# A change to a kernel

A Trainium2 kernel in raw Bass for eight cores. Each change is traced through the code before it is run; then its result is given, and at the end why.

## The inputs

From the reference program:

~~~python
kernel_name = 'mk_decoder_postln_d2_seqx_r8_44b737'
~~~

The reference program's inputs, by name, type and shape, before any split over the cores:

~~~text
x: float32 [32, 64, 256]
ctx_1024: float32 [32, 64, 128]
mask_BxS2_bf1: bool [32, 64]
L0_attn_Wq: float32 [256, 256]
L0_attn_Wk: float32 [16, 256]
L0_attn_Wv: float32 [16, 256]
L0_attn_Wo: float32 [256, 256]
L0_xattn_Wq: float32 [256, 2048]
L0_xattn_Wk: float32 [128, 2048]
L0_xattn_Wv: float32 [128, 2048]
L0_xattn_Wo: float32 [2048, 256]
L0_xattn_gq: float32 [128]
L0_xattn_gk: float32 [128]
L0_ffn_w_gate: int8 [256, 1024]
L0_ffn_w_up: int8 [256, 1024]
L0_ffn_w_down: int8 [1024, 256]
L0_ffn_s_gate: float32 [1024]
L0_ffn_s_up: float32 [1024]
L0_ffn_s_down: float32 [256]
L1_attn_Wq_c: float32 [256, 64]
L1_attn_Wq_up: float32 [64, 2048]
L1_attn_Wk: float32 [256, 128]
L1_attn_Wv: float32 [256, 128]
L1_attn_W_comp: float32 [4096, 128]
L1_attn_q_norm_w: float32 [128]
L1_attn_k_norm_w: float32 [128]
L1_attn_sink: float32 [16]
L1_attn_Wg: float32 [4, 512, 256]
L1_attn_Wo: float32 [1024, 256]
L1_xattn_Wq: float32 [256, 2048]
L1_xattn_Wk: float32 [128, 1024]
L1_xattn_Wv: float32 [128, 1024]
L1_xattn_Wo: float32 [2048, 256]
L1_ffn_wq_gate: int32 [704, 256]
L1_ffn_s_gate: float32 [704]
L1_ffn_wq_up: int32 [704, 256]
L1_ffn_s_up: float32 [704]
L1_ffn_wq_down: int32 [256, 704]
L1_ffn_s_down: float32 [256]
~~~

## The kernel

This version passes the check below. Parts that the changes do not touch are left out, as marked.

~~~python
from contextlib import ExitStack
import concourse.bass as bass
from concourse import mybir
F32 = mybir.dt.float32
BF16 = mybir.dt.bfloat16
F32R = mybir.dt.float32r
I32 = mybir.dt.int32
I8 = mybir.dt.int8
U8 = mybir.dt.uint8
ALU = mybir.AluOpType
ACT = mybir.ActivationFunctionType
AX = mybir.AxisListType
NCORES = 8
P = 128
B, T, D = 32, 64, 256
CB = B // NCORES
CN = CB * T
NT = CN // P
KD = D // P
H, HD = 16, 128
NP = H // 2
NU = H // 4
KV = 8
NB = 4
W1 = T + NB
NEG = -1e30
LN_EPS = 1e-5
FF0 = 1024 // P
# ... lines 29 to 35 stand in the diff
    turned0, valued0 = (lambda p: [("vt0", p)] if p < NP else []), (lambda p: [("v0", p, j) for j in both])
    early = [("k0", i) for i in range(8)] + turned0(0) + turned0(1)
    for p in range(NP - 1):
        early += valued0(p) + turned0(p + 2)
# ... lines 40 to 50 stand in the diff
    for n, name in enumerate(steps):
        b = KEY_BANK[name] if name in KEY_BANK else threes[name] if name in threes else (0, 1, 7)[n % 3] if n < len(early) else n % 2
        uses[b] = uses.get(b, 0) + 1
# ... lines 54 to 59 stand in the diff
    def count(self, ins):
        ins.then_inc(self.sem, 1)
        self.n += 1
        return self.n
    def then(self, ins):
        self.eng.wait_ge(self.sem, self.count(ins))
def build(nc, a, out):
    ctx = ExitStack()
    step_no = {name: n for name, (n, _, _) in STEP_AT.items()}
    with ctx:
        def sb(name, shape, dt=F32):
            return ctx.enter_context(nc.sbuf_tensor(name, shape, dt))
        def sem(name):
            return ctx.enter_context(nc.semaphore(name))
# ... lines 74 to 77 left out
        def view(region, at, *shape):
            n = 1
            for s in shape:
                n *= s
            v = region[:, at:at + n]
            if len(shape) == 2:
                v = v.rearrange("p (a b) -> p a b", b=shape[1])
            if len(shape) == 3:
                v = v.rearrange("p (a b c) -> p a b c", b=shape[1], c=shape[2])
            return v
# ... lines 88 to 95 left out
        first = sb("first", [P, 800])
        early = sb("early", [P, 456])
        late = sb("late", [P, 828])
        Y = sb("Y", [P, NT, D])
        VT = sb("VT", [P, 2, 2 * CN])
        Eflat = sb("E", [P, 2 * 8 * W1])
        PT = sb("PT", [P, 1024])
        OT = sb("OT", [P, 2048])
        HL, HLr = two_types("HL", 2048)
        small = sb("small", [P, 640])
        identb = sb("identb", [P, P], BF16)
# ... lines 107 to 112 stand in the diff
        sinkneg = sb("sinkneg", [P, H])
        sinkexp = sb("sinkexp", [P, H])
        sink8 = sb("sink8", [P, NU, 8])
        sinkexp8 = sb("sinkexp8", [P, NU, 8])
        rq = sb("rq", [P, NU, 8])
        kss, krs0 = sb("kss", [P, NT, H]), sb("krs0", [P, NT, H])
        mx, sm, rs = sb("mx", [P, 8]), sb("sm", [P, 8]), sb("rs", [P, 8])
        cb = sb("cb", [P, 2, 8, NB + 1])
        csum, cinv = sb("csum", [P, 8]), sb("cinv", [P, 8])
        bst = sb("bst", [P, NT, 6])
# ... lines 123 to 129 stand in the diff
        keep, blockmask, cols = view(late, 0, T), view(late, 64, NB), view(late, 68, 40)
        cos1, sin1, turn1 = view(late, 108, T), view(late, 172, T)[0:64], view(late, 236, T)
        sd0, sd1, sinkB = view(late, 300, D), view(late, 556, D), view(late, 812, H)
# ... lines 133 to 138 left out
        x1v_w, x1o_w, x1k_w, up_w = view(S1, 0, KV, HD), view(S1, 1024, H, D), view(S1, 5120, KV, HD), view(S1, 6144, NU, 4, P)
        f1_f32, f1_tail = view(S1, 0, 4096), view(S1, 4096, D)
# ... lines 141 to 144 left out
        kraw, qT = view(S5, 0, NT, H, HD), view(S5, 0, H, CN)
# ... lines 146 to 154 left out
        qcT, keysT, vals = view(S7, 0, CN), view(S7, 256, CB, W1), view(S7, 528, CB, HD)
        l1t1, l1t2, l1k = (view(S7, 1040 + CN * j, CN) for j in range(3))
        rotA, rotB = view(S7, 1808, 2, 2 * CN), view(S7, 2832, 2, 2 * CN)
        keysS = view(S7, 5136, CB, W1)
        x1q_hi = view(S7r, 1040, KD, H * HD)
        ckv, ckt, kwB = view(S7, 3856, HD)[0:16], view(S7, 3984, HD)[0:16], view(S7, 4112, HD)[0:16]
# ... lines 161 to 169 stand in the diff
        E64 = Eflat[:, 0:2 * 8 * T].rearrange("p (r g k) -> p r g k", r=2, k=T)
        E = Eflat[:].rearrange("p (r g k) -> p r g k", r=2, k=W1)
# ... lines 172 to 174 left out
        f1_parts = ((f1g, f1_raw[0], slice(0, P), (slice(None), slice(0, FF1N))),
# ... lines 176 to 179 left out
        (d_x, d_first, d_early, d_a0, d_a0o, d_xv, d_xq, d_const, d_f0, d_l1, d_l1o, d_up, d_comp, d_x1, d_kw, d_x1q, d_f1, d_ck, d_out) = (
            sem("d_" + n) for n in ("x", "first", "early", "a0", "a0o", "xv", "xq", "const", "f0", "l1", "l1o", "up", "comp", "x1", "kw",
                                    "x1q", "f1", "ck", "out"))
        d_xk, d_xo = [sem(f"d_xk{i}") for i in range(2)], [sem(f"d_xo{i}") for i in range(2)]
        v_own, a_own, g_own = sem("v_own"), sem("a_own"), sem("g_own")
        const_v, const_g, const_a = sem("const_v"), sem("const_g"), sem("const_a")
        step_mm, step_free = sem("step_mm"), {b: sem(f"step_free{b}") for b in (0, 1, 4, 5, 7)}
        xt_psum, xt_ready = sem("xt_psum"), sem("xt_ready")
        y_done, y_read, ln_var, ln_log, ln_std, ln_done = (sem(n) for n in ("y_done", "y_read", "ln_var", "ln_log", "ln_std", "ln_done"))
        a0_w, a0_qmm, a0_kmm, a0_vmm, a0_q, a0_k, a0_vbd, a0_kbd = (
# ... lines 190 to 196 stand in the diff
        f_xhi, f_xlo, f_mm, f_silu, f_hid, f_hhi, f_hlo, f_down = (
            [sem(f"f{i}_{n}") for i in range(2)] for n in ("xhi", "xlo", "mm", "silu", "hid", "hhi", "hlo", "down"))
        (l_qcmm, l_qc, l_kmm, l_kcp, l_vmm, l_ckmm, l_cksum, l_ksq, l_ksum, l_kln, l_krs, l_keys, l_v, l_ckss, l_ckln, l_ckrs, l_ckv, l_ckT) = (
            sem("l_" + n) for n in ("qcmm", "qc", "kmm", "kcp", "vmm", "ckmm", "cksum", "ksq", "ksum", "kln", "krs", "keys", "v", "ckss", "ckln",
                                    "ckrs", "ckv", "ckT"))
        class Unit:
            s_done = s_free = z_ready = tanh = exp = cz = cexp = p_ready = t_done = pt_ready = v_done = ot_a = ot_v = o_done = None
        def unit(n, *more):
            U = Unit()
            U.s_done, U.s_free, U.exp, U.p_ready, U.t_done, U.pt_ready, U.o_done = (
                sem(f"{n}_{w}") for w in ("s_done", "s_free", "exp", "p_ready", "t_done", "pt_ready", "o_done"))
            return U, [sem(f"{n}_{w}") for w in more]
# ... lines 209 to 211 left out
        U4, _ = unit("xa1")
        def scale_bank(n):
            return (3, 7, 6)[n]
        def score_bank3(u):
            return 4 if u == 1 else 2
        def bank(i, n=512):
            return ps[:, i, 0:n]
        def step_bank(*step):
            return STEP_AT[step][1]
        def wait_copied(eng, *step):
            _, b, use = STEP_AT[step]
            eng.wait_ge(step_free[b], use)
# ... lines 224 to 226 left out
        def _(sp):
# ... lines 228 to 244 left out
            sp.wait_ge(step_mm, step_no["v0", NP - 1, 1] + 1)
# ... lines 246 to 249 left out
            sp.wait_ge(step_mm, step_no["q0", NP - 1] + 1)
            load(S2[:], a["x1_q"], d_x1q)
            sp.wait_ge(U1.s_done, NU)
# ... lines 253 to 255 left out
            sp.wait_ge(l_ckv, 1)
            for b in range(CB):
                sp.dma_start(vals[T:W1, b, :], ckv[NB * b:NB * b + NB, :]).then_inc(d_ck, 16)
            sp.wait_ge(step_mm, step_no["v1", NP - 1, 1] + 1)
# ... lines 260 to 268 left out
        def _(g):
            order = Order(g, g_own)
            g.memset(ones[:], 1.0).then_inc(const_g, 1)
# ... lines 272 to 277 stand in the diff
                g.tensor_tensor(kbd[:, b, :].rearrange("p (h k) -> p h k", k=T),
                                k0T[:, b * T:(b + 1) * T].unsqueeze(1).broadcast_to([P, 8, T]),
# ... lines 280 to 313 left out
        def _(pe):
            mm = pe.matmul
            issued = []
            def step(*name):
# ... lines 318 to 320 left out
                _, b, use = STEP_AT[name]
                if use >= 2:
                    pe.wait_ge(step_free[b], use - 1)
# ... lines 324 to 330 left out
            def cross_keys0(i):
# ... lines 332 to 337 left out
                mm(bank(b), ctxT[:, t * P:(t + 1) * P], xk_w[:, q * 512:(q + 1) * 512], start=True, stop=True).then_inc(step_mm, 1)
# ... lines 339 to 350 left out
            def values_out(vo, p, half, o_w, slot, shared):
                b = step(vo, p, half)
                wait_copied(pe, "vt" + vo[1], slot)
                for j in range(2):
                    for l in range(2):
                        s = 2 * half + j
                        x = VT[:, slot % 2, (p % 2 if shared else l) * CN + s * T:(p % 2 if shared else l) * CN + (s + 1) * T]
                        last = mm(ps[64 * l:64 * l + 64, b, j * D:(j + 1) * D], x, o_w[:, 2 * p + l, :], start=True, stop=True,
                                  skip_group_check=True)
                last.then_inc(step_mm, 1)
# ... lines 361 to 371 left out
            def turned1(gr):
                if gr == 0:
                    pe.wait_ge(d_x1, 16)
                values_turned("vt1", gr, x1v_w)
            def values1_pair(p):
                for half in range(2):
                    values_out("v1", p, half, x1o_w, p // 2, True)
# ... lines 379 to 383 left out
            def queries(name, i, w):
                b = step(name, i)
                for l in range(2):
                    h = 2 * i + l
                    for k in range(KD):
# ... lines 389 to 407 stand in the diff
                    mm(bank(b), identb[:], vmaskb[:].rearrange("p q t l k -> p (q t l k)"), start=True, stop=False, skip_group_check=True)
                for q in range(2):
# ... lines 410 to 428 left out
            def weigh_pairs(U, L, u):
                pe.wait_ge(U.pt_ready, u + 1)
                if u == 0:
                    pe.wait_ge(y_read, L + 1)
                for q in range(2):
                    for t in range(NT):
                        for j in range(2):
                            last = mm(ps[64 * j:64 * j + 64, 6, t * D:(t + 1) * D], PTx[:, u % 2, q, t, j * T:(j + 1) * T],
                                      VO[:, 2 * u + q, 2 * t + j, :], start=u == 0 and q == 0 and t == 0, stop=u == NU - 1 and q == 1,
                                      skip_group_check=True)
                last.then_inc(y_done if u == NU - 1 else U.o_done, 1)
# ... lines 440 to 466 left out
            for i in range(2):
                for k in range(KD):
                    last = mm(ps[:, 5, i * CN:(i + 1) * CN], a0q_w[:, k, i * P:(i + 1) * P], XT[:, k, :], start=k == 0, stop=k == 1,
                              skip_group_check=True)
# ... lines 471 to 508 left out
            wait_copied(pe, *max((n for n in STEPS[:STEPS.index(("q0", 0))] if step_bank(*n) == 7), key=STEPS.index))
# ... lines 510 to 513 left out
            def score1(u):
                for i in (2 * u, 2 * u + 1):
                    wait_copied(pe, "kt0", i)
                    wait_copied(pe, "q0", i)
# ... lines 518 to 520 left out
            for i in range(NP):
                queries("q0", i, xq_w)
# ... lines 523 to 529 stand in the diff
                    score1(1)
                    query_scales(0)
# ... lines 532 to 538 stand in the diff
                turn_pairs(U1, u)
                weigh_pairs(U1, 1, u - 1)
            weigh_pairs(U1, 1, NU - 1)
            turned1(0)
            turned1(1)
            values1_pair(0)
# ... lines 545 to 547 left out
            def ffn(i, weights):
# ... lines 549 to 554 left out
                for j in range(nj + 2):
# ... lines 556 to 566 left out
                    if j >= 2:
                        q, m = j - 2, sizes[j - 2]
                        pe.wait_ge(f_hhi[i], q + 1)
                        if q == 0:
                            pe.wait_ge(y_read, L + 1)
                        for n, (h, w) in enumerate(downs):
                            if h is h_lo:
                                pe.wait_ge(f_hlo[i], q + 1)
                            for t in range(NT):
                                last = mm(Yp[:, t, :], h[0:m, q % 2, t * P:(t + 1) * P], w[2][0:m, q, :],
                                          start=n == 0 and q == 0 and t == 0, stop=n == len(downs) - 1 and q == nj - 1,
                                          skip_group_check=True)
# ... lines 579 to 581 left out
            turned1(2)
            for p in (2, 3):
# ... lines 584 to 590 stand in the diff
                for j in range(2):
                    last = mm(ps[64 * j:64 * j + 64, 2, 0:CN], cq_w[:, k, :], XT[:, k, :], start=k == 0, stop=k == 1, skip_group_check=True)
            last.then_inc(l_qcmm, 1)
            for k in range(KD):
                last = mm(ps[:, 3, 0:CN], k1_w[:, k, :], XT[:, k, :], start=k == 0, stop=k == 1)
# ... lines 596 to 602 stand in the diff
                if u >= 2:
                    pe.wait_ge(U3.s_free, u)
# ... lines 605 to 614 left out
            def values3():
                for b in range(CB):
                    for k in range(KD):
                        last = mm(ps[0:64, 4, b * P:(b + 1) * P], XT[:, k, b * T:(b + 1) * T], v1_w[:, k, :], start=k == 0, stop=k == 1,
                                  skip_group_check=True)
                last.then_inc(l_vmm, 1)
                pe.wait_ge(l_ksq, 1)
                mm(ps[:, 2, 0:CN], ones[:], l1k, start=True, stop=True).then_inc(l_ksum, 1)
            def rope_pair(u):
                qr, qp = step("qr", u), step("qp", u)
                for a in range(2):
                    first = mm(ps[:, qr, a * CN:(a + 1) * CN], up_w[0:64, u, a, :], qcT[0:64, :], start=True, stop=True, skip_group_check=True)
                    second = mm(ps[:, qp, a * CN:(a + 1) * CN], up_w[64:P, u, a, :], qcT[64:P, :], start=True, stop=True, skip_group_check=True)
                first.then_inc(step_mm, 1)
                second.then_inc(step_mm, 1)
            def plain(u):
                qn = step("qn", u)
                for a in range(2):
                    last = mm(ps[:, qn, a * CN:(a + 1) * CN], up_w[0:64, u, 2 + a, :], qcT[0:64, :], start=True, stop=True, skip_group_check=True)
                last.then_inc(step_mm, 1)
# ... lines 635 to 664 stand in the diff
                    for h in range(4):
                        last = mm(ps[:, 7, half * CN:(half + 1) * CN], wg_w[:, 4 * u + h, half * P:(half + 1) * P], OTu[:, u % 2, :, h, :],
                                  start=h == 0, stop=h == 3, skip_group_check=True)
                last.then_inc(g_mm, 1)
            def project(u):
                pe.wait_ge(g_cp, u + 1)
                if u == 0:
                    pe.wait_ge(y_read, 4)
                for half in range(KD):
                    for t in range(NT):
# ... lines 675 to 684 stand in the diff
                    for t in range(NT):
# ... lines 686 to 698 stand in the diff
                        last = mm(o, vals[0:W1, 2 * t + j, :], PTl[0:W1, :, t, :, j * T:(j + 1) * T], start=True, stop=True,
                                  skip_group_check=True)
                last.then_inc(U3.v_done, 1)
                if u + 2 < NU:
# ... lines 703 to 752 left out
        def _(act):
            act_ = act.activation
            def step_copy(dst, step):
                n, b, _ = STEP_AT[step]
                act.wait_ge(step_mm, n + 1)
                act_(dst, bank(b), ACT.Copy).then_inc(step_free[b], 1)
            def xt_copy(n):
                act.wait_ge(xt_psum, n)
# ... lines 761 to 776 stand in the diff
                act_(e0[:, u % 2, :], e0[:, u % 2, :], ACT.Exp, scale=0.25).then_inc(U0.exp, 1)
            def raw_keys(i):
# ... lines 779 to 783 left out
            act_(q0T.rearrange("p a n -> p (a n)"), bank(5), ACT.Copy).then_inc(a0_q, 1)
# ... lines 785 to 790 left out
            for u in range(4):
# ... lines 792 to 794 left out
                act_(PT0, bank(3), ACT.Copy).then_inc(U0.pt_ready, 1)
                for p in (2 * u, 2 * u + 1):
                    if p < NP - 1:
                        values_copy("v0", p, 1)
                    if p + 2 < NP:
                        step_copy(VT[:, p % 2, :], ("vt0", p + 2))
                    if p == 2 * u and u + 2 < 4:
# ... lines 802 to 808 stand in the diff
                n, b, _ = STEP_AT["kt0", i]
                act.wait_ge(step_mm, n + 1)
                act_(kT0[:, 2 * i:2 * i + 2, :].rearrange("p h n -> p (h n)"), bank(b), ACT.Copy, scale=gqk_c).then_inc(step_free[b], 1)
# ... lines 812 to 814 left out
            ln_rstd(0)
            values_copy("v0", NP - 1, 1)
# ... lines 817 to 831 stand in the diff
                act_(E64[:, u % 2], E64[:, u % 2], ACT.Exp, scale=HD ** -0.5).then_inc(U.exp, 1)
            def turned_pairs(U, u):
                act.wait_ge(U.t_done, u + 1)
                if u >= 2:
                    act.wait_ge(U.o_done, u - 1)
                act_(PTx[:, u % 2].rearrange("p q t m -> p (q t m)"), bank(2 + u % 2), ACT.Copy).then_inc(U.pt_ready, 1)
# ... lines 838 to 850 stand in the diff
            for u in (2, 3):
                turned_pairs(U1, u)
            turned1(0)
            turned1(1)
# ... lines 855 to 858 left out
            def ffn(i, sg, xt_no, L):
# ... lines 860 to 864 left out
                act_(x_hi.rearrange("p k n -> p (k n)"), bank(7), ACT.Copy).then_inc(f_xhi[i], 1)
                for j in range(nj + 1):
                    if j < nj:
# ... lines 868 to 871 left out
                        act_(silu_b[0:m, j % 2, :], ps[0:m, 2 + j % 2, 0:CN], ACT.Silu, scale=sg[0:m, j:j + 1]).then_inc(f_silu[i], 1)
                    if j >= 1:
# ... lines 874 to 877 left out
                        act_(h_hi[0:m, (j - 1) % 2, :], silu_b[0:m, (j - 1) % 2, :], ACT.Copy).then_inc(f_hhi[i], 1)
                act.preload_act_table_set("natural_log_exp_and_others")
            ffn(0, sg0, 2, 2)
            turned1(2)
            ln_rstd(2)
            for step_ in (("v1", 2, 0), ("v1", 2, 1), ("v1", 3, 1)):
# ... lines 884 to 890 stand in the diff
                n, b, _ = STEP_AT["qn", u]
# ... lines 892 to 922 stand in the diff
                act_(sw, sw, ACT.Tanh, scale=1.0 / 50.0).then_inc(U3.tanh, 1)
                act.wait_ge(U3.tanh, u + 1)
                for q in range(2):
                    for l in range(2):
                        h = 4 * u + 2 * q + l
                        x = E[:, u % 2, 4 * q:4 * q + 4, 0:T].rearrange("p (t l) k -> p l t k", l=2)[:, l]
# ... lines 929 to 937 stand in the diff
                    act.wait_ge(U3.v_done, u)
                act_(PT[0:W1, :].rearrange("p (q m) -> p q m", q=2), ps[0:W1, 4:6, :], ACT.Copy).then_inc(U3.pt_ready, 1)
# ... lines 940 to 942 left out
                act_(OTu[:, u % 2, 1].rearrange("p h m -> p (h m)"), bank(1), ACT.Copy).then_inc(U3.ot_a, 1)
                if u + 2 < NU:
                    exp3(u + 2)
                if u == 0:
                    act.wait_ge(d_x1q, 16)
                    act.wait_ge(rope_done, NP)
                    act.wait_ge(d_ck, 16 * CB)
                cut = slice(512 * u, 512 * u + 512)
# ... lines 951 to 958 stand in the diff
                if k == 2:
                    ln_rstd(3)
            act.wait_ge(xt_psum, 4)
            act_(x_hi.rearrange("p k n -> p (k n)"), bank(7), ACT.Copy).then_inc(q1_xhi, 1)
            for i in range(NP):
                step_copy(qT[:, 2 * i:2 * i + 2, :].rearrange("p h n -> p (h n)"), ("q1", i))
# ... lines 965 to 968 left out
            def ffn1_high(u):
                if u == 0:
                    act.wait_ge(f1_int, 5)
                for w, src, p, at in f1_parts[u:u + 1]:
                    act_(w[0][(p,) + at], src, ACT.Copy).then_inc(f1_hi, 1)
# ... lines 974 to 983 left out
        def _(v):
            order = Order(v, v_own)
            tt, ts_, red = v.tensor_tensor, v.tensor_scalar, v.tensor_reduce
            def layer_norm(L, scale_row=None, beside=None):
                v.wait_ge(y_done, L + 1)
                if scale_row is None:
                    tt(Y[:], Yp, X[:], ALU.add).then_inc(y_read, 1)
                else:
                    tt(Y[:], Yp, scale_row.unsqueeze(1).broadcast_to([P, NT, D]), ALU.mult).then_inc(y_read, 1)
                v.wait_ge(y_read, L + 2)
# ... lines 994 to 1004 left out
                for t in range(NT):
                    ts_(X[:, t, :], Y[:, t, :], mv[:, t, 0:1], rstd[:, t:t + 1], ALU.subtract, ALU.mult).then_inc(ln_done, 1)
# ... lines 1007 to 1010 left out
                v.wait_ge(step_mm, step_no[step] + 1)
                return step_bank(*step)
# ... lines 1013 to 1022 stand in the diff
            v.wait_ge(a0_kmm, 1)
            v.tensor_copy(k0T, bank(2, CN)).then_inc(a0_k, 1)
            v.wait_ge(a0_vmm, 1)
            v.wait_ge(const_g, 2)
            for j in range(2):
                cp = v.tensor_copy(v0bd[64 * j:64 * j + 64, :, 16 * j:16 * j + 16],
# ... lines 1029 to 1031 left out
            cp.then_inc(a0_vbd, 1)
            def raw_keys(i):
                t, q = i % 2, i // 2
                b = step_wait(("k0", i))
                v.tensor_copy(kraw[:, t, 4 * q:4 * q + 4, :].rearrange("p h n -> p (h n)"), bank(b)).then_inc(step_free[b], 1)
            def key_sums(i):
                t, q = i % 2, i // 2
                v.wait_ge(k_sq, i + 1)
                red(kss[:, t, 4 * q:4 * q + 4], ksq[:, i, :].rearrange("p (h n) -> p h n", n=HD), AX.X, ALU.add).then_inc(k_red, 1)
# ... lines 1041 to 1055 left out
            def sinks():
                order.then(ts_(sinkneg[:], sinkB, 0.0, -1.0, ALU.max, ALU.mult))
                order.then(tt(sinkexp[:], sinkB, sinkneg[:], ALU.add))
                for t in range(NT):
                    pick_t = lambda x: x[:].rearrange("p u (q t l) -> p (u q) t l", q=2, t=NT)[:, :, t, :]
                    order.then(v.tensor_copy(pick_t(sink8), sinkB.rearrange("p (q l) -> p q l", l=2)))
                    cp = v.tensor_copy(pick_t(sinkexp8), sinkexp[:].rearrange("p (q l) -> p q l", l=2))
                    if t < NT - 1:
                        order.then(cp)
                cp.then_inc(const_v, 1)
# ... lines 1066 to 1083 left out
            for u in range(4):
# ... lines 1085 to 1098 left out
                v.tensor_copy(OT0[:, u % 2, :], bank(2, P)).then_inc(U0.ot_v, 1)
# ... lines 1100 to 1102 left out
            def turned_keys(i):
                b = step_wait(("kt0", i))
                v.tensor_scalar(kT0[:, 2 * i:2 * i + 2, :].rearrange("p h n -> p (h n)"), bank(b), gqk_c, None,
                                ALU.mult).then_inc(step_free[b], 1)
# ... lines 1107 to 1119 left out
            def softmax_scale(U, u):
                v.wait_ge(U.s_free, u + 1)
                tt(E64[:, u % 2], E64[:, u % 2], over(rq[:, u, :], T), ALU.mult).then_inc(U.z_ready, 1)
            def softmax_divide(U, u, masked=False):
# ... lines 1124 to 1126 left out
                order.then(v.reciprocal(rs[:], sm[:]))
                if masked:
                    by_tile = rs[:].rearrange("p (q t l) -> p q t l", q=2, t=NT)
                    order.then(tt(by_tile, by_tile, anykey[:].unsqueeze(1).unsqueeze(3).broadcast_to([P, 2, NT, 2]), ALU.mult))
                tt(e, e, over(rs[:], T), ALU.mult).then_inc(U.p_ready, 1)
            def query_scales(n):
# ... lines 1133 to 1140 stand in the diff
                v.wait_ge(r_rq, n + 1)
            for i in range(NP):
                b = step_wait(("q0", i))
                v.tensor_copy(qT[:, 2 * i:2 * i + 2, :].rearrange("p h n -> p (h n)"), bank(b)).then_inc(step_free[b], 1)
# ... lines 1145 to 1167 left out
            def ffn(i, su, xt_no):
# ... lines 1169 to 1173 left out
                for j in range(nj + 1):
# ... lines 1175 to 1179 left out
                    if j >= 1:
                        m = sizes[j - 1]
                        v.wait_ge(f_hhi[i], j)
                        tt(h_lo[0:m, (j - 1) % 2, :], silu_b[0:m, (j - 1) % 2, :], h_hi[0:m, (j - 1) % 2, :].bitcast(F32),
# ... lines 1184 to 1191 stand in the diff
            turnq = turn1.unsqueeze(1).broadcast_to([P, 2 * CB, T])
            r3 = lambda x: x.rearrange("p (b t) -> p b t", t=T)
# ... lines 1194 to 1196 left out
            order.then(tt(r3(l1t2[32:64, :]), r3(ps[0:32, 3, 0:CN]), sinb[0:32], ALU.mult))
            v.tensor_copy(l1t1[64:P, :], ps[64:P, 3, 0:CN]).then_inc(l_kcp, 1)
            order.then(tt(l1t1[0:64, :], l1t1[0:64, :], l1t2[0:64, :], ALU.add))
# ... lines 1200 to 1210 stand in the diff
                    tt(qT[rows, h:h + 2, :].rearrange("p h n -> p (h n)"), rotA[rows, u % 2, :], rotB[rows, u % 2, :],
                       ALU.add).then_inc(rope_done, 1)
            v.wait_ge(l_ckmm, 1)
            order.then(v.tensor_copy(ckt, ps[0:16, 5, 0:HD]))
# ... lines 1215 to 1224 left out
            v.scalar_tensor_tensor(out=ckv, in0=ckt, scalar=cks[:, 2:3], in1=kwB, op0=ALU.mult, op1=ALU.mult).then_inc(l_ckv, 1)
            rotate(1)
            v.wait_ge(l_krs, 1)
# ... lines 1228 to 1239 stand in the diff
            def out_copy3(u):
                v.wait_ge(U3.v_done, u + 1)
                if u >= 2:
                    v.wait_ge(U3.o_done, u - 1)
                v.tensor_copy(OTu[:, u % 2, 0].rearrange("p h m -> p (h m)"), bank(0)).then_inc(U3.ot_v, 1)
            def front3(u):
# ... lines 1246 to 1249 left out
                tt(e.rearrange("p (q g) k -> p q g k", q=2), ps[:, score_bank3(u):score_bank3(u) + 2, 0:4 * W1].rearrange("p q (g k) -> p q g k", k=W1),
                   rq[:, u, :].rearrange("p (q g) -> p q g", q=2).unsqueeze(3).broadcast_to([P, 2, 4, W1]), ALU.mult).then_inc(U3.s_free, 1)
# ... lines 1252 to 1276 left out
            def group_copy(u):
                v.wait_ge(g_mm, u + 1)
                if u >= 2:
                    v.wait_ge(U3.o_done, u - 1)
                v.tensor_copy(VT[:, u % 2, :], bank(7)).then_inc(g_cp, 1)
# ... lines 1282 to 1290 stand in the diff
                    group_copy(u - 1)
                if u + 1 < NU:
                    back3(u + 1)
                out_copy3(u)
                if u + 2 < NU:
# ... lines 1296 to 1300 left out
            tt(x_lo.rearrange("p k n -> p (k n)"), bank(7), x_hi.rearrange("p k n -> p (k n)").bitcast(F32), ALU.subtract).then_inc(q1_xlo, 1)
# ... lines 1302 to 1311 left out
def tables():
# ... lines 1313 to 1316 left out
    key = np.arange(T)
    seen = key[None, :] <= tok[:, None]
    th0 = (f(1.0) / f(10000.0) ** (np.arange(0, 8, 2, dtype=f) / f(8))).astype(f)
    fr0 = (np.arange(H, dtype=f)[:, None] * th0[None, :]).astype(f)
    part = np.arange(D) % 16
# ... lines 1322 to 1336 left out
def layouts(i):
    import numpy as np
    g = {k: np.asarray(v) for k, v in i.items()}
    straight = np.array([0, 2, 4, 6, 1, 3, 5, 7, 8, 10, 12, 14, 9, 11, 13, 15])
    partner = np.array([1, 3, 5, 7, 0, 2, 4, 6, 9, 11, 13, 15, 8, 10, 12, 14])
    heads = 16 * np.arange(H)[:, None]
    qT, kT = g["L0_attn_Wq"].T, g["L0_attn_Wk"].T
# ... lines 1344 to 1363 left out
    plain = np.stack([np.concatenate([up4[:, :, 1, a][..., 64:], up4[:, :, 0, a][..., 64:]], 2) for a in range(2)], 2)
# ... lines 1365 to 1404 left out
~~~

## The check

Each version is built for the chip and then run in the instruction-level simulator with its race detector on. The run must end, and the outputs must be finite and agree with the reference within bounds. A version can fail by a data race, a semaphore race, a deadlock, NaN or inf, wrong values, a read of memory that it has not written, or a refusal by the build. The simulator fills memory that was never written with NaN and refuses most reads of bytes that still belong to an earlier tile. The race detector takes semaphore waits and drains, with what follows from them, as order. Queue order serves between TensorE's matmuls and transposes, except in the row-tile case below; on another engine it does not order a compute instruction's write after an earlier compute instruction's read, whatever the distance. It also counts as data races, when nothing orders them, two engines on one PSUM bank and 32-partition quadrant, reads included; two matmuls from different row tiles of one tiling mode into one bank and quadrant; and two Pool instructions in which different Q7 cores both read or both write the same 16 partitions, the cores being counted from each operand's start partition. A wait on an engine's compute instruction covers its earlier compute instructions. Most reads of SBUF or PSUM bytes last written under another tensor's name are refused, padding included.

## Change 1, to the kernel above

~~~diff
--- before.py
+++ after.py
@@ -29,7 +29,6 @@
 FF1_SIZES = [128] * 5 + [64]
 FF1N = 704
 FF1P = 6 * P
-BESIDE = {1: ("v1", 5, 0), 2: ("v1", 5, 1)}
 KEY_BANK = {("kt0", 2): 4, ("kt0", 3): 5, ("kt0", 6): 4, ("kt0", 7): 5}
 def step_order():
     both = (0, 1)
@@ -40,11 +39,8 @@
     early += [("kt0", 0), ("kt0", 1)] + valued0(NP - 1)
     turned1, valued1 = (lambda g: [("vt1", g)]), (lambda g: [("v1", p, j) for p in (2 * g, 2 * g + 1) for j in both])
     late = [("kt0", i) for i in range(2, 8)] + [("q0", i) for i in range(NP)]
-    late += turned1(0) + turned1(1) + valued1(0) + turned1(2) + valued1(1) + turned1(3) + valued1(2)[0:2]
-    rope = []
-    for u in range(NU):
-        rope += [("qr", u), ("qp", u), ("qn", u)] + ([BESIDE[u]] if u in BESIDE else [])
-    rope += valued1(3)
+    late += turned1(0) + turned1(1) + valued1(0) + turned1(2) + valued1(1) + turned1(3)
+    rope = [(name, u) for u in range(NU) for name in ("qr", "qp", "qn")] + valued1(2) + valued1(3)
     rest = [("k1", i) for i in range(4)] + [("q1", i) for i in range(NP)]
     steps, uses, at = early + late + rope + rest, {}, {}
     threes = {name: (0, 1, 7)[n % 3] for n, name in enumerate(rope)}
@@ -54,6 +50,7 @@
         at[name] = (n, b, uses[b])
     return steps, at
 STEPS, STEP_AT = step_order()
+LAST_V1 = {b: max((n for n in STEPS if n[0] == "v1" and STEP_AT[n][1] == b), key=STEPS.index) for b in (0, 1, 7)}
 class Order:
     def __init__(self, eng, sem):
         self.eng, self.sem, self.n = eng, sem, 0
@@ -107,6 +104,7 @@
         causalb = sb("causalb", [P, 8, T], BF16)
         ones = sb("ones", [P, P])
         pick = sb("pick", [P, 64])
+        picks = sb("picks", [P, 2, 36])
         vmask8 = sb("vmask8", [P, NT, T], U8)
         vmaskb = sb("vmaskb", [P, 2, NT, 2, T], BF16)
         anykey = sb("anykey", [P, NT])
@@ -123,7 +121,8 @@
         mv = sb("mv", [P, NT, 2])
         std, rstd = sb("std", [P, NT]), sb("rstd", [P, NT])
         cks = sb("cks", [16, 4])
-        eps5, eps6, eps6b, minus128 = (sb(n, [P, 1]) for n in ("eps5", "eps6", "eps6b", "minus128"))
+        eps = sb("eps", [P, 4])
+        eps5, eps6, eps6b, minus128 = (eps[:, i:i + 1] for i in range(4))
         ps = ctx.enter_context(nc.psum_tensor("ps", [P, 8, 512], F32))
         XT, a0k_w, a0v_w = view(first, 0, KD, CN), view(first, 512, KD, P), view(first, 768, KD, 16)
         ident, causal, headmask, ctxT = view(early, 0, P), view(early, P, T), view(early, 192, 8), view(early, 200, CN)
@@ -161,9 +160,10 @@
         cq_w, k1_w, v1_w = view(small, 0, KD, 64), view(small, 128, KD, HD), view(small, 384, KD, HD)
         raw0 = view(HL, 0, 1536).bitcast(I32)
         SQ = view(OT, 0, 2, 4, CN)
+        SQ1 = OT[:].rearrange("p (s i a m) -> p s i a m", s=2, i=2, a=2)
         silu_b = view(OT, 0, 2, CN)
         OTu = OT[:].rearrange("p (s t h m) -> p s t h m", s=2, t=NT, h=4)
-        rrow = view(VT[:].rearrange("p a b -> p (a b)"), 0, CN)
+        rrows = [view(VT[:].rearrange("p a b -> p (a b)"), 0, CN)] * 2 + [view(PT, 0, CN)]
         PT0, OT0 = view(PT, 0, 512), view(PT, 512, 2, P)
         PTx = PT[:].rearrange("p (s q t m) -> p s q t m", s=2, q=2, t=NT)
         PTl = PT[:].rearrange("p (q t l m) -> p q t l m", q=2, t=NT, l=2)
@@ -190,7 +190,7 @@
             sem("a0_" + n) for n in ("w", "qmm", "kmm", "vmm", "q", "k", "vbd", "kbd"))
         k_sq, k_red, k_ln, k_rs, k_norm = (sem("k_" + n) for n in ("sq", "red", "ln", "rs", "norm"))
         q_sq, q_sum, r_ln, r_row, r_T, r_rq = (sem(n) for n in ("q_sq", "q_sum", "r_ln", "r_row", "r_T", "r_rq"))
-        rope_done = sem("rope_done")
+        rope_done, plain_done, rot_read = sem("rope_done"), sem("plain_done"), sem("rot_read")
         f0_cvt, f1_cvt, f1_hi, f1_int = (sem(n) for n in ("f0_cvt", "f1_cvt", "f1_hi", "f1_int"))
         q1_whi, q1_wlo, q1_xhi, q1_xlo = (sem("q1_" + n) for n in ("whi", "wlo", "xhi", "xlo"))
         g_mm, g_cp = sem("g_mm"), sem("g_cp")
@@ -272,6 +272,11 @@
             g.memset(v0bd, 0.0).then_inc(const_g, 1)
             order.then(g.memset(pick[:], 0.0))
             g.memset(pick[:, 32:33], 1.0).then_inc(const_g, 1)
+            order.then(g.memset(picks[:], 0.0))
+            for i, rows in ((0, slice(0, 64)), (1, slice(64, P))):
+                g.memset(picks[rows, i, 3:4], 1.0).then_inc(const_g, 1)
+                g.memset(picks[rows, 1 - i, 19:20], 1.0).then_inc(const_g, 1)
+            g.wait_ge(const_g, 7)
             g.wait_ge(d_early, 16)
             g.wait_ge(a0_k, 1)
             for b in range(CB):
@@ -389,19 +394,29 @@
                         last = mm(ps[:, b, l * CN:(l + 1) * CN], w[:, k, h * HD:(h + 1) * HD], XT[:, k, :], start=k == 0, stop=k == 1,
                                   skip_group_check=True)
                 last.then_inc(step_mm, 1)
-            def square_sums(n, u):
-                first, last_, b = ((0, 1, scale_bank(0)), (2, 3, scale_bank(1)))[u // 2] if n == 0 else (0, NU - 1, scale_bank(2))
-                pe.wait_ge(q_sq, NP * n + 2 * u + 2)
-                if n == 1 and u == 0:
-                    pe.wait_ge(y_read, 4)
+            def square_sums(u):
+                first, last_, b = ((0, 1, scale_bank(0)), (2, 3, scale_bank(1)))[u // 2]
+                pe.wait_ge(q_sq, 2 * u + 2)
                 for g in range(4):
                     last = mm(ps[32 * g:32 * g + 32, b, 0:CN], pick[:, 32 - u:64 - u], SQ[:, u % 2, g, :], start=u == first, stop=u == last_,
                               skip_group_check=True)
                 last.then_inc(q_sum, 1)
+            def turned_sums(u):
+                wait_copied(pe, "qr", u)
+                wait_copied(pe, "qn", u)
+                if u == 0:
+                    pe.wait_ge(const_g, 7)
+                    pe.wait_ge(y_read, 4)
+                for i in range(2):
+                    for a in range(2):
+                        last = mm(ps[32 * a:32 * a + 32, scale_bank(2), 0:CN], picks[:, i, 3 - u:35 - u], SQ1[:, u % 2, i, a, :],
+                                  start=u == 0 and i == 0, stop=u == NU - 1 and i == 1, skip_group_check=True)
+                last.then_inc(q_sum, 1)
             def query_scales(n):
+                m = (P, P, 64)[n]
                 pe.wait_ge(r_row, n + 1)
                 for t in range(NT):
-                    last = pe.transpose(ps[:, scale_bank(n), t * P:(t + 1) * P], rrow[:, t * P:(t + 1) * P], ident)
+                    last = pe.transpose(ps[:, scale_bank(n), t * P:t * P + m], rrows[n][0:m, t * P:(t + 1) * P], ident[0:m, 0:m])
                 last.then_inc(r_T, 1)
             def score(U, u, b, w, keys, masked=False):
                 if masked:
@@ -523,7 +538,7 @@
                 if i == 1:
                     pe.wait_ge(const_g, 3)
                 if i >= 2 and i % 2 == 0:
-                    square_sums(0, i // 2 - 1)
+                    square_sums(i // 2 - 1)
                 if i == 3:
                     score1(0)
                 if i == 4:
@@ -532,7 +547,7 @@
                 if i == 6:
                     score1(2)
             turn_pairs(U1, 0)
-            square_sums(0, NU - 1)
+            square_sums(NU - 1)
             score1(3)
             query_scales(1)
             for u in range(1, NU):
@@ -584,7 +599,6 @@
                 values1_pair(p)
             transposes(3)
             turned1(3)
-            values1_pair(4)
             pe.wait_ge(xt_ready, 2)
             pe.wait_ge(d_l1, 16)
             for k in range(KD):
@@ -596,7 +610,7 @@
             last.then_inc(l_kmm, 1)
             def score3(u):
                 pe.wait_ge(rope_done, 2 * u + 2)
-                wait_copied(pe, "qn", u)
+                pe.wait_ge(plain_done, 2 * u + 2)
                 if u == 0:
                     pe.wait_ge(l_keys, 4)
                     pe.wait_ge(l_v, 1)
@@ -635,30 +649,29 @@
             compressed()
             pe.wait_ge(l_qc, 1)
             pe.wait_ge(d_up, 16)
-            for u in range(NU):
+            rope_pair(0)
+            plain(0)
+            values3()
+            rope_pair(1)
+            plain(1)
+            pe.wait_ge(l_ckv, 1)
+            pe.wait_ge(l_kcp, 1)
+            pe.transpose(ps[:, 3, 0:16], ckv, ident[0:16, 0:16]).then_inc(l_ckT, 1)
+            turned_sums(0)
+            for u in range(2, NU):
                 rope_pair(u)
                 plain(u)
-                if u in BESIDE:
-                    _, p, half = BESIDE[u]
-                    values_out("v1", p, half, x1o_w, p // 2, True)
-                if u == 0:
-                    values3()
-                if u == 1:
-                    pe.wait_ge(l_ckv, 1)
-                    pe.wait_ge(l_kcp, 1)
-                    pe.transpose(ps[:, 3, 0:16], ckv, ident[0:16, 0:16]).then_inc(l_ckT, 1)
-                if u >= 1:
-                    square_sums(1, u - 1)
+                turned_sums(u - 1)
             score3(0)
+            turned_sums(NU - 1)
             score3(1)
-            square_sums(1, NU - 1)
             def group_product(u):
                 pe.wait_ge(U3.ot_v, u + 1)
                 pe.wait_ge(U3.ot_a, u + 1)
                 if u == 0:
                     pe.wait_ge(d_l1o, 16)
                     pe.wait_ge(r_rq, 3)
-                    wait_copied(pe, "v1", NP - 1, 1)
+                    wait_copied(pe, *LAST_V1[7])
                 else:
                     pe.wait_ge(g_cp, u)
                 for half in range(KD):
@@ -675,10 +688,11 @@
                         last = mm(Yp[:, t, :], VT[:, u % 2, half * CN + t * P:half * CN + (t + 1) * P], wo_w[:, KD * u + half, :],
                                   start=u == 0 and half == 0 and t == 0, stop=u == NU - 1 and half == KD - 1, skip_group_check=True)
                 last.then_inc(y_done if u == NU - 1 else U3.o_done, 1)
-            values_out("v1", NP - 2, 0, x1o_w, (NP - 2) // 2, True)
+            values_out("v1", 4, 0, x1o_w, 2, True)
             query_scales(2)
-            values_out("v1", NP - 2, 1, x1o_w, (NP - 2) // 2, True)
-            values1_pair(NP - 1)
+            values_out("v1", 4, 1, x1o_w, 2, True)
+            values1_pair(5)
+            values1_pair(6)
             for u in range(NU):
                 pe.wait_ge(U3.p_ready, u + 1)
                 for q in range(2):
@@ -686,13 +700,15 @@
                         for l in range(2):
                             last = pe.transpose(ps[0:W1, 4 + q, (t * 2 + l) * P:(t * 2 + l + 1) * P], E[:, u % 2, (q * NT + t) * 2 + l, :], ident)
                 last.then_inc(U3.t_done, 1)
+                if u == 0:
+                    values1_pair(7)
                 if u >= 1:
                     group_product(u - 1)
                 pe.wait_ge(U3.pt_ready, u + 1)
                 if u == 0:
                     pe.wait_ge(d_ck, 16 * CB)
-                    wait_copied(pe, "v1", NP - 2, 1)
-                    wait_copied(pe, "v1", NP - 1, 0)
+                    for b in range(2):
+                        wait_copied(pe, *LAST_V1[b])
                 for t in range(NT):
                     for j in range(2):
                         o = bank(t).rearrange("p (q l m) -> p q l m", q=2, l=2)[:, :, :, j * T:(j + 1) * T]
@@ -761,16 +777,17 @@
                 act_(XT.rearrange("p k n -> p (k n)"), bank(7), ACT.Copy).then_inc(xt_ready, 1)
             def ln_rstd(L):
                 act.wait_ge(ln_var, L + 1)
-                act_(std[:], mv[:, :, 1], ACT.Ln, bias=eps5[:, 0:1]).then_inc(ln_log, 1)
+                act_(std[:], mv[:, :, 1], ACT.Ln, bias=eps5).then_inc(ln_log, 1)
                 act.wait_ge(ln_log, L + 1)
                 act_(rstd[:], std[:], ACT.Exp, scale=-0.5).then_inc(ln_std, 1)
             def values_copy(vo, p, half):
                 step_copy(VO[:, p, 2 * half:2 * half + 2, :].rearrange("p b n -> p (b n)"), (vo, p, half))
             def q_scales(n, scale, bias):
+                m = (P, P, 64)[n]
                 act.wait_ge(q_sum, (NU // 2, NU, 2 * NU)[n])
-                act_(rrow, ps[:, scale_bank(n), 0:CN], ACT.Ln, scale=scale, bias=bias).then_inc(r_ln, 1)
+                act_(rrows[n][0:m], ps[0:m, scale_bank(n), 0:CN], ACT.Ln, scale=scale, bias=bias[0:m]).then_inc(r_ln, 1)
                 act.wait_ge(r_ln, n + 1)
-                act_(rrow, rrow, ACT.Exp, scale=-0.5).then_inc(r_row, 1)
+                act_(rrows[n][0:m], rrows[n][0:m], ACT.Exp, scale=-0.5).then_inc(r_row, 1)
             act.preload_act_table_set("natural_log_exp_and_others")
             def exp0(u):
                 act.wait_ge(U0.s_free, u + 1)
@@ -802,7 +819,7 @@
                         exp0(u + 2)
                 if u == 1:
                     act.wait_ge(k_red, 8)
-                    act_(kss[:], kss[:], ACT.Ln, scale=1.0 / HD, bias=eps5[:, 0:1]).then_inc(k_ln, 1)
+                    act_(kss[:], kss[:], ACT.Ln, scale=1.0 / HD, bias=eps5).then_inc(k_ln, 1)
                     act.wait_ge(k_ln, 1)
                     act_(krs0[:], kss[:], ACT.Exp, scale=-0.5).then_inc(k_rs, 1)
             def turned_keys(i):
@@ -817,15 +834,11 @@
             turned_keys(2)
             turned_keys(4)
             xt_copy(1)
-            def squares(n, i):
+            def squares(i):
                 u, half = divmod(i, 2)
-                if n == 0:
-                    wait_copied(act, "q0", i)
-                else:
-                    act.wait_ge(rope_done, i + 1)
-                    wait_copied(act, "qn", u)
+                wait_copied(act, "q0", i)
                 if u >= 2:
-                    act.wait_ge(q_sum, NU * n + u - 1)
+                    act.wait_ge(q_sum, u - 1)
                 act_(SQ[:, u % 2, 2 * half:2 * half + 2, :], qT[:, 2 * i:2 * i + 2, :], ACT.Square).then_inc(q_sq, 1)
             def exp_pairs(U, u):
                 act.wait_ge(U.z_ready if U is U1 else U.s_free, u + 1)
@@ -838,13 +851,13 @@
             def turned1(gr):
                 step_copy(VT[:, gr % 2, :], ("vt1", gr))
             for i in range(NP):
-                squares(0, i)
+                squares(i)
                 if i == 4:
-                    q_scales(0, 1.0 / HD, eps5[:, 0:1])
+                    q_scales(0, 1.0 / HD, eps5)
                 if i in (5, 6):
                     exp_pairs(U1, i - 5)
             turned_pairs(U1, 0)
-            q_scales(1, 1.0 / HD, eps5[:, 0:1])
+            q_scales(1, 1.0 / HD, eps5)
             exp_pairs(U1, 2)
             turned_pairs(U1, 1)
             exp_pairs(U1, 3)
@@ -884,7 +897,6 @@
                 values_copy(*step_)
             xt_copy(3)
             turned1(3)
-            values_copy("v1", 4, 1)
             act.wait_ge(l_qcmm, 1)
             act_(qcT, ps[:, 2, 0:CN], ACT.Copy).then_inc(l_qc, 1)
             def plain_copy(u):
@@ -892,31 +904,34 @@
                 act.wait_ge(step_mm, n + 1)
                 for q, rows in ((0, slice(64, P)), (1, slice(0, 64))):
                     h = 4 * u + 2 * q
-                    cp = act_(qT[rows, h:h + 2, :].rearrange("p h n -> p (h n)"), ps[rows, b, :], ACT.Copy)
-                cp.then_inc(step_free[b], 1)
+                    act_(qT[rows, h:h + 2, :].rearrange("p h n -> p (h n)"), ps[rows, b, :], ACT.Copy).then_inc(plain_done, 1)
+                if u >= 2:
+                    act.wait_ge(q_sum, NU + u - 1)
+                act_(SQ1[:, u % 2, 1].rearrange("p a m -> p (a m)"), bank(b), ACT.Square).then_inc(step_free[b], 1)
+            def turned_squares(u):
+                _, b, _ = STEP_AT["qr", u]
+                act.wait_ge(rot_read, u + 1)
+                act_(SQ1[:, u % 2, 0].rearrange("p a m -> p (a m)"), bank(b), ACT.Square).then_inc(step_free[b], 1)
             act.wait_ge(l_kcp, 1)
             act_(l1k, ps[:, 3, 0:CN], ACT.Square).then_inc(l_ksq, 1)
             plain_copy(0)
             act.wait_ge(l_cksum, 1)
             act_(ckv, ckt, ACT.Square, accum_out=cks[:, 0:1]).then_inc(l_ckss, 1)
             act.wait_ge(l_ckss, 1)
-            act_(cks[:, 1:2], cks[:, 0:1], ACT.Ln, scale=1.0 / HD, bias=eps6[0:16, 0:1]).then_inc(l_ckln, 1)
+            act_(cks[:, 1:2], cks[:, 0:1], ACT.Ln, scale=1.0 / HD, bias=eps6[0:16]).then_inc(l_ckln, 1)
             act.wait_ge(l_ckln, 1)
             act_(cks[:, 2:3], cks[:, 1:2], ACT.Exp, scale=-0.5).then_inc(l_ckrs, 1)
             act.wait_ge(const_v, 3)
             act_(sinkexp8[:], sinkexp8[:], ACT.Exp).then_inc(const_a, 1)
             act.wait_ge(l_ksum, 1)
-            act_(l1k, ps[:, 2, 0:CN], ACT.Ln, scale=1.0 / HD, bias=eps6[:, 0:1]).then_inc(l_kln, 1)
+            act_(l1k, ps[:, 2, 0:CN], ACT.Ln, scale=1.0 / HD, bias=eps6).then_inc(l_kln, 1)
             act.wait_ge(l_kln, 1)
             act_(l1k, l1k, ACT.Exp, scale=-0.5).then_inc(l_krs, 1)
             for u in range(NU):
-                if u + 1 < NU:
-                    plain_copy(u + 1)
-                for i in (2 * u, 2 * u + 1):
-                    squares(1, i)
-                if u + 1 in BESIDE:
-                    values_copy(*BESIDE[u + 1])
-            q_scales(2, 1.0, eps6b[:, 0:1])
+                if u >= 1:
+                    plain_copy(u)
+                turned_squares(u)
+            q_scales(2, 1.0, eps6b)
             def exp3(u):
                 act.wait_ge(U3.s_free, u + 1)
                 sw = E[:, u % 2, :, 0:T]
@@ -929,9 +944,12 @@
                         act_(x, x, ACT.Exp, scale=50.0, bias=sinkneg[:, h:h + 1]).then_inc(U3.exp, 1)
                 act.wait_ge(U3.cz, u + 1)
                 act_(cb[:, u % 2], cb[:, u % 2], ACT.Exp).then_inc(U3.cexp, 1)
-            for u in range(2):
-                exp3(u)
-                values_copy("v1", 6 + u, 1)
+            exp3(0)
+            values_copy("v1", 4, 1)
+            values_copy("v1", 5, 1)
+            exp3(1)
+            values_copy("v1", 6, 1)
+            values_copy("v1", 7, 1)
             for u in range(NU):
                 act.wait_ge(U3.t_done, u + 1)
                 if u >= 1:
@@ -951,8 +969,8 @@
                 act_(x1q_hi[:, :, cut], x1q_w[:, :, cut], ACT.Copy).then_inc(q1_whi, 1)
                 act.wait_ge(d_f1, 32)
                 part = f1_f32[:, 1024 * u:1024 * u + 1024]
-                act_(part, part.bitcast(I32), ACT.Identity, bias=minus128[:, 0:1]).then_inc(f1_int, 1)
-            act_(f1_tail[0:64], f1_tail[0:64].bitcast(I32), ACT.Identity, bias=minus128[0:64, 0:1]).then_inc(f1_int, 1)
+                act_(part, part.bitcast(I32), ACT.Identity, bias=minus128).then_inc(f1_int, 1)
+            act_(f1_tail[0:64], f1_tail[0:64].bitcast(I32), ACT.Identity, bias=minus128[0:64]).then_inc(f1_int, 1)
             act.preload_act_table_set("natural_log_exp_and_others")
             for k in range(4):
                 step_copy(kT1[:, 2 * k:2 * k + 2, :].rearrange("p h n -> p (h n)"), ("k1", k))
@@ -1013,10 +1031,10 @@
             def values_copy(vo, p, half):
                 b = step_wait((vo, p, half))
                 v.tensor_copy(VO[:, p, 2 * half:2 * half + 2, :].rearrange("p b n -> p (b n)"), bank(b)).then_inc(step_free[b], 1)
-            v.memset(minus128[:], -128.0)
-            v.memset(eps5[:], 1e-5).then_inc(y_read, 1)
-            v.memset(eps6[:], 1e-6)
-            v.memset(eps6b[:], 1e-6 * HD)
+            v.memset(minus128, -128.0)
+            v.memset(eps5, 1e-5).then_inc(y_read, 1)
+            v.memset(eps6, 1e-6)
+            v.memset(eps6b, 1e-6 * HD)
             v.wait_ge(d_early, 16)
             order.then(v.tensor_copy(identb[:], ident))
             v.tensor_copy(causalb[:], causal.unsqueeze(1).broadcast_to([P, 8, T])).then_inc(const_v, 1)
@@ -1133,8 +1151,11 @@
                 units = (slice(0, NU // 2), slice(NU // 2, NU), slice(0, NU))[n]
                 v.wait_ge(r_T, n + 1)
                 for t in range(NT):
-                    cp = v.tensor_copy(rq[:].rearrange("p u (q t l) -> p u q t l", q=2, t=NT)[:, units, :, t, :],
-                                       ps[:, scale_bank(n), t * P:(t + 1) * P].rearrange("p (q l r) -> p r q l", q=2, l=2)[:, units])
+                    if n < 2:
+                        row = ps[:, scale_bank(n), t * P:(t + 1) * P].rearrange("p (q l r) -> p r q l", q=2, l=2)
+                    else:
+                        row = ps[:, scale_bank(n), t * P:t * P + 64].rearrange("p (l q r) -> p r q l", q=2, l=2)
+                    cp = v.tensor_copy(rq[:].rearrange("p u (q t l) -> p u q t l", q=2, t=NT)[:, units, :, t, :], row[:, units])
                     if t == 0:
                         order.then(cp)
                 cp.then_inc(r_rq, 1)
@@ -1184,8 +1205,7 @@
                            ALU.subtract).then_inc(f_hlo[i], 1)
             ffn(0, su0, 2)
             layer_norm(2, sd0)
-            for p in range(3, 5):
-                values_copy("v1", p, 0)
+            values_copy("v1", 3, 0)
             cosb = cos1[0:64].unsqueeze(1).broadcast_to([64, CB, T])
             sinb = sin1.unsqueeze(1).broadcast_to([64, CB, T])
             cosq = cos1.unsqueeze(1).broadcast_to([P, 2 * CB, T])
@@ -1200,11 +1220,11 @@
             def rotate(u):
                 b = step_wait(("qr", u))
                 straight = tt(r3(rotA[:, u % 2, :]), r3(bank(b)), cosq, ALU.mult)
-                straight.then_inc(step_free[b], 1)
+                straight.then_inc(rot_read, 1)
                 b = step_wait(("qp", u))
                 crossed = tt(r3(rotB[:, u % 2, :]), r3(bank(b)), turnq, ALU.mult)
                 crossed.then_inc(step_free[b], 1)
-                wait_copied(v, "qr", u)
+                v.wait_ge(rot_read, u + 1)
                 wait_copied(v, "qp", u)
                 for q, rows in ((0, slice(0, 64)), (1, slice(64, P))):
                     h = 4 * u + 2 * q
@@ -1228,12 +1248,12 @@
             v.wait_ge(l_kcp, 1)
             v.scalar_tensor_tensor(out=keysT[:, :, 0:T], in0=r3(l1t1), scalar=qkw_c, in1=r3(l1k), op0=ALU.mult,
                                    op1=ALU.mult).then_inc(l_keys, 1)
-            rotate(2)
             v.wait_ge(l_ckT, 1)
             ts_(keysT[:, :, T:W1], ps[:, 3, 0:16].rearrange("p (b n) -> p b n", n=NB), qw_c, None, ALU.mult).then_inc(l_keys, 1)
             v.wait_ge(l_keys, 2)
             for lower, upper in ((slice(0, 64), slice(64, P)), (slice(64, P), slice(0, 64))):
                 v.tensor_copy(keysS[lower], keysT[upper]).then_inc(l_keys, 1)
+            rotate(2)
             rotate(3)
             query_scales(2)
             v.wait_ge(const_a, 1)
@@ -1282,9 +1302,11 @@
             front3(0)
             compressed3(0)
             front3(1)
-            values_copy("v1", 6, 0)
+            values_copy("v1", 4, 0)
+            values_copy("v1", 5, 0)
             back3(0)
             compressed3(1)
+            values_copy("v1", 6, 0)
             values_copy("v1", 7, 0)
             for u in range(NU):
                 if u >= 1:
~~~

### Trace

1. Hunks in order.
   - `BESIDE` goes. The `late` steps lose `v1` 4, and `rope` becomes `qr,qp,qn` for each u, then `v1` 4 to 7. `LAST_V1` is new.
   - `picks` [128,2,36] is new, and four [P,1] constants merge into `eps`.
   - `SQ1` is a new view of `OT`. `rrows[2]` moves from `VT` to `PT`.
   - Semaphores `plain_done` and `rot_read` are new. Pool memsets raise `const_g` to 7.
   - PE: `square_sums(u)` serves layer 0 only, `turned_sums` replaces it in layer 1, and `query_scales(2)` uses 64 rows. `score3` waits on `plain_done`, and the `v1` pairs move.
   - ACT: `plain_copy` adds a Square, `turned_squares` is new, and copies move.
   - DVE: `rotate` increments `rot_read`, the layout of the row that `query_scales(2)` copies into `rq` changes, `rotate(2)` moves, and copies move.

2. Step table. `early` has 34 names. `late` has 6+8+12 = 26, so `rope` starts at 60. Within `rope`, index % 3 gives `qr` bank 0, `qp` bank 1 and `qn` bank 7 for every u. From index 12: (4,0) b0, (4,1) b1, (5,0) b7, (5,1) b0, (6,0) b1, (6,1) b7, (7,0) b0, (7,1) b1. `LAST_V1` is therefore {0:(7,0), 1:(7,1), 7:(6,1)}. PE issues qr,qp,qn 0..3, then v1 4,5,6, then 7 inside u=0, which is the table order, so each `step_mm` number stays right.

3. Pool. `order.then(g.memset(picks[:], 0.0))` waits before the half writes. Rows 64.. start at partition 64, so core 0 writes where core 4 wrote zeros. Could that race? The wait on the zero memset separates them, and it also covers the earlier `pick` write. Among the four half writes the same core serves the same partitions, and `g.wait_ge(const_g, 7)` separates what follows. The count is ones 1, v0bd 2, pick 3, then four, making 7. Whether unprinted lines use `const_g` further is not visible.

4. Values of the sums. `picks[:, i, 3-u:35-u]` spans 3:35 at u=0 and 0:32 at u=3, inside 36. Column 3 lands at row u and column 19 at row 16+u. For i=0 (`qr`) rows 0:64 go to u and rows 64: to 16+u; i=1 (`qn`) is swapped. `rotate` puts q=0 in rows 0:64, and `plain_copy` puts q=0 in rows 64:P, so row u is q=0 and row 16+u is q=1. Squares are taken before rotation. The rotation pairs elements by cos and signed sin inside one head's 64 rows, so the sum is kept. Row 32a+16q+u matches `"p (l q r) -> p r q l"` with r=16, l=a, as h = 4u+2q+a.

5. Accumulation in bank 6. `start=u == 0 and i == 0` falls once for a=0 (quadrant 0) and once for a=1 (quadrant 1). The Trainium skill's PSUM page gives the cleared zone as the bank times the quadrants written, so neither group clears the other. All 32 rows of each are written, unused ones with 0, so `Ln` sees 0 plus `eps6b`, which is finite. `pe.wait_ge(y_read, 4)` keeps the earlier contents until they have been read.

6. `SQ1` reuse. At u=2 ACT waits `q_sum >= NU+1 = 5`, which is `turned_sums(0)` after four layer-0 increments. At u=3 it waits 6. `turned_squares(u)` has no `q_sum` wait of its own: is slot 0, half i=0 overwritten early? ACT runs `plain_copy(u)` first, and that wait precedes it. At u=0 the old `silu_b` readers lie before the layer norm whose `ln_var` ACT has already awaited. PE reads after `wait_copied` on `qr` and `qn`, whose increments sit on the Squares.

7. Bank 0 has two readers, DVE's `straight` and ACT's Square. `act.wait_ge(rot_read, u + 1)` orders them, and PE's next `qr` waits for the Square. Bank 7 is read by ACT alone; the increment is on the last of three reads, and a wait covers the earlier two. `rotA` slot 0 at `rotate(2)`: the adds of `rotate(0)` precede `order.then(v.tensor_copy(ckt, ...))`. Those of `rotate(1)` precede the awaited `l_keys` 2, so slot 1 at `rotate(3)` is ordered as well.

8. Is there a cycle early in the rope? `qr1` needs `turned_squares(0)`, which stands after ACT's `l_ksum` wait. PE issues `values3()`, with `l_ksum`, before `rope_pair(1)`. PE's `l_ckv` wait then needs `l_ckrs`, already served. DVE's `l_ckT` follows `plain(1)`, needing only `plain_copy(0)`. DVE then runs `rotate(2)`, fed by `rope_pair(2)`, whose needs are `turned_squares(1)` and `rotate(1)`. At u=3 `qr3` needs `turned_squares(2)`, hence `rotate(2)`, which waits on nothing later. `turned_sums(3)` follows the first score; `plain_copy(3)` needs `turned_sums(1)` only. No cycle there.

9. Tail. (4,0) waits for `qr3` to be read; `query_scales(2)` then feeds DVE's `front3`. (5,1) waits for DVE's (4,0), placed after `front3(1)`, whose scores are issued. (6,0) waits for ACT's (4,1) after `exp3(0)`, and (6,1) for DVE's (5,0). `p_ready` 1 needs `back3(0)`, which follows those copies. (7,0) needs ACT's (5,1), ahead of `exp3(1)`; (7,1) needs DVE's (6,0), after `compressed3(1)`. ACT's (7,1) copy precedes its `t_done` 1 wait, already met by then. This closes without a ring.

10. Buffers behind the moved pairs. `VT[:,0]` is read by pairs 4 and 5 after `query_scales(2)`; the row now lives in `PT`, so it is not clobbered. `PT`'s former readers ended with U1. Its next ACT write waits `U3.t_done` 1, raised after the row's transposes. Rows 0:64 alone are written, and `rrows[n][0:m]` with `ident[0:m, 0:m]` reads those alone. `group_copy` writes `VT` after `g_mm`, which PE raises after pair 7. Bank 7 for the group product waits `LAST_V1[7]`, and banks 0,1 wait the others. `x1o_w` is guarded by SP's wait on the step of ("v1",7,1), still its last reader.

11. Removed pair 4 before `l_qcmm`: its waits were on banks 0/1. Banks 2 and 3 are still guarded by `pe.wait_ge(xt_ready, 2)` and ACT's place in its queue. `eps` slices are written in separate columns and sliced legally as [P,1]. SBUF grows by 288 bytes for `picks`, less what merging saves; the total cannot be formed.

12. Weighing: no fault was met. The riskiest access is ACT's Square of bank 0 into `SQ1`, closed by `act.wait_ge(rot_read, u + 1)` and the `q_sum` wait in `plain_copy`. Remaining doubt lies in unprinted uses of `const_g` and in space. The forecast is that the version passes.

Verdict before the run: it passes the check (chance of passing: 80 in 100).

### Result

The version passed the check.

## Why change 1 passed

A near version failed with a data race:

~~~text
RaceCondition: Serialization hazard (Pool instruction with Q7 core 0 writing SBUF partitions 64-79 then Pool instruction with Q7 core 4 writing SBUF partitions 64-79): the earlier instruction is Pool instruction #13 and engine Pool is only synchronized with Pool instructions through #9 when the current instruction issues; two Q7 cores both reading, or both writing, the same 16 SBUF partitions at the same time can corrupt data and hang the Pool engine (seen on trn2 hardware). Make the Pool engine wait for the earlier instruction's completion before it issues the current one.
Earlier instruction:
[cut]
~~~

From that version to this one:

~~~diff
--- before.py
+++ after.py
@@ -164,5 +164,5 @@
         silu_b = view(OT, 0, 2, CN)
         OTu = OT[:].rearrange("p (s t h m) -> p s t h m", s=2, t=NT, h=4)
-        rrow = view(VT[:].rearrange("p a b -> p (a b)"), 0, CN)
+        rrows = [view(VT[:].rearrange("p a b -> p (a b)"), 0, CN)] * 2 + [view(PT, 0, CN)]
         PT0, OT0 = view(PT, 0, 512), view(PT, 512, 2, P)
         PTx = PT[:].rearrange("p (s q t m) -> p s q t m", s=2, q=2, t=NT)
@@ -277,4 +277,5 @@
                 g.memset(picks[rows, i, 3:4], 1.0).then_inc(const_g, 1)
                 g.memset(picks[rows, 1 - i, 19:20], 1.0).then_inc(const_g, 1)
+            g.wait_ge(const_g, 7)
             g.wait_ge(d_early, 16)
             g.wait_ge(a0_k, 1)
@@ -416,5 +417,5 @@
                 pe.wait_ge(r_row, n + 1)
                 for t in range(NT):
-                    last = pe.transpose(ps[:, scale_bank(n), t * P:t * P + m], rrow[0:m, t * P:(t + 1) * P], ident[0:m, 0:m])
+                    last = pe.transpose(ps[:, scale_bank(n), t * P:t * P + m], rrows[n][0:m, t * P:(t + 1) * P], ident[0:m, 0:m])
                 last.then_inc(r_T, 1)
             def score(U, u, b, w, keys, masked=False):
@@ -785,7 +786,7 @@
                 m = (P, P, 64)[n]
                 act.wait_ge(q_sum, (NU // 2, NU, 2 * NU)[n])
-                act_(rrow[0:m], ps[0:m, scale_bank(n), 0:CN], ACT.Ln, scale=scale, bias=bias[0:m]).then_inc(r_ln, 1)
+                act_(rrows[n][0:m], ps[0:m, scale_bank(n), 0:CN], ACT.Ln, scale=scale, bias=bias[0:m]).then_inc(r_ln, 1)
                 act.wait_ge(r_ln, n + 1)
-                act_(rrow[0:m], rrow[0:m], ACT.Exp, scale=-0.5).then_inc(r_row, 1)
+                act_(rrows[n][0:m], rrows[n][0:m], ACT.Exp, scale=-0.5).then_inc(r_row, 1)
             act.preload_act_table_set("natural_log_exp_and_others")
             def exp0(u):
~~~

The place most easily broken is the Pool prologue. `order.then(g.memset(picks[:], 0.0))` waits for itself, but the four half writes after it only raise `const_g`. The two on `slice(64, P)` start at partition 64, so Q7 core 0 writes partitions 64-79. In a Pool instruction that starts at partition 0 and spans all 128, core 4 serves those partitions. The message gives the rule: two cores both writing the same 16 partitions need a wait for the earlier instruction, and Pool queue order gives none. `g.wait_ge(const_g, 7)` supplies it: `ones`, `v0bd` and `pick` make 3, the four half writes make 7.

The near version lacks that line. The other lines that differ move the `q_scales(2)` row from `VT` to `PT`; they change no Pool instruction, so they cannot remove this hazard. The near version's next waits in Pool, `d_early` and `a0_k`, are counts from a DMA and from VectorE and cover no Pool memset. The message fits: Pool is synchronized through #9, likely the awaited zero memset, so #13 is likely the last half write, `picks[rows, 1 - i, 19:20]` with i=1. The later instruction is cut; likely it is the first `kbd` product. Among the half writes themselves each 16-partition block keeps one core, and the columns that they write there differ, so none is needed there.

On a chip. No chip run of this version is shown, and a pass in the simulator leaves that open.

The trace in hindsight. The forecast was right. Step 3 decided it: it counted cores from the start partition, recounted 7, and named the wait that the near version lacks.

Step 7 is false in "adds of `rotate(0)` precede `order.then(v.tensor_copy(ckt, ...))`": that copy stands directly after the definition of `rotate`, with no call between, so `rotate(0)` comes later, in left-out lines. The order before `rotate(2)` likely comes from `v.wait_ge(l_keys, 2)`. Step 8's "after `rotate(0)`" is false too: `l_cksum` comes before it, in the same left-out lines.

Step 10 is false in "read by pairs 4 and 5 after `query_scales(2)`": half (4, 0) is issued before it.

Step 12 named another access as riskiest. The pass settles its doubts on unprinted `const_g` uses and on space.

To carry over. When Pool writes are added that start at partition 64, check that Pool waits for their completion before a Pool instruction spanning all 128 partitions, since the cores are counted from each operand's start.
